# A change to a kernel

A Trainium2 kernel in raw Bass for eight cores. Each change is traced through the code before it is run; then its result is given, and at the end why.

## The inputs

From the reference program:

~~~python
kernel_name = 'mk_audio_tower_d1_tok_audfeat1024_r4_edd173'
~~~

The reference program's inputs, by name, type and shape, before any split over the cores:

~~~text
x: float32 [128, 250, 256]
L0_tok_w: float32 [256, 256]
L0_attn_time_maa_x: float32 [256]
L0_attn_time_maa_wkvrg: float32 [5, 256]
L0_attn_tm_w1: float32 [256, 160]
L0_attn_tm_w2: float32 [5, 32, 256]
L0_attn_time_decay: float32 [256]
L0_attn_td_w1: float32 [256, 64]
L0_attn_td_w2: float32 [64, 256]
L0_attn_time_faaaa: float32 [16, 16]
L0_attn_Wr: float32 [256, 256]
L0_attn_Wk: float32 [256, 256]
L0_attn_Wv: float32 [256, 256]
L0_attn_Wg: float32 [256, 256]
L0_attn_Wo: float32 [256, 256]
L0_attn_ln_w: float32 [256]
L0_attn_ln_b: float32 [256]
L0_ffn_combine_weights: float32 [2048, 8]
L0_ffn_top_idx: int32 [512, 8]
L0_ffn_W1: float32 [8, 256, 1024]
L0_ffn_b1: float32 [8, 1024]
L0_ffn_W2: float32 [8, 1024, 256]
L0_ffn_b2: float32 [8, 256]
~~~

## The kernel

This version passes the check below. Parts that the changes do not touch are left out, as marked.

~~~python
from contextlib import ExitStack
import concourse.bass as bass
from concourse import mybir
F32 = mybir.dt.float32
I32 = mybir.dt.int32
BF16 = mybir.dt.bfloat16
ALU = mybir.AluOpType
ACT = mybir.ActivationFunctionType
AX_X = mybir.AxisListType.X
P = 128
C = 256
NC = C // P
T = 125
B = 128
NCORES = 8
BL = B // NCORES
EPS = 1e-5
SIZES = (4, 4, 4, 4)
NG = len(SIZES)
assert sum(SIZES) == BL
STARTS = tuple(sum(SIZES[:g]) * T for g in range(NG))
GB = max(SIZES)
GT = GB * T
K = 16
HEADS = P // K
LORA = 32
NMIX = 5
DW = 64
UNITS = NC * K
BATCH = 4
BATCHES = UNITS // BATCH
QUAD = 32
PAIR, KV_RING = 2, 2
VREP_RING, RING, RS_RING = 6, 4, 10
assert K % PAIR == VREP_RING % PAIR == 0
MADE = 6
E, CAP, FF, NTOK = 8, 512, 1024, 2048
NF = FF // P
TPE = CAP // P
HALVES = 2
NH = NF // HALVES
W_RING = 2 * HALVES
EARLY = 5
MOE = "moe"
MSEQ = -(-NTOK // T)
MFULL = MSEQ // NCORES
MT = MFULL * T + NTOK - (MSEQ - 1) * T
MTILES = -(-MT // P)
PLACES = 104
PASSES = -(-MT // PLACES)
assert PLACES <= P
assert MSEQ == NCORES * MFULL + 1 and MT <= STARTS[NG - 2]
COL = {"maa_x": 0, "maa": NC, "decay": NC * 6, "u": NC * 7, "ln_w": NC * 8, "ln_b": NC * 9}
NPAR = NC * 10
AHEAD_SLOT = {"tok0": 0, "tok1": 1, "mean": 4, "var": 7}
AHEAD_STEP = {"gate": 3, "cent": 5, "xn": 9, "sx": 10, "xxx": 11}
DIFF_STEP = 26
FRONT_SLOT = {"m": 12, "m4": 18, "td": 17, "ww0": 19, "ww1": 19, "v0": 18, "v1": 19, "k0": 21, "k1": 22, "r0": 24, "r1": 25,
              **{f"delta{c}{f}": (14, 16, 14, 20, 20)[f] for f in range(NMIX) for c in range(NC)}}
RK_LAG, NOW_LAG, OUT_ADD_LAG = 3, 2, 2
PLACES_STEP = {"place": 19, "turn": 24, "take": 26}
MIX_PART = {0: 0, 2: 1, 1: 2, 3: 0, 4: 1}
MIX_AFTER = {3: "td", 4: "v1"}
LOAD_STEP = 10
GATE_SLOT = {"g0": 1, "g1": 2}
RUK_SLOT = {"ruk0": 3, "ruk1": 8}
TABLE_SLOTS = {**{(n, u): name for n in range(NG) for u, name in ((7, "exp"), (12, "tanh"), (20, "exp"), (31, "tanh"))},
               (NG - 1, 4): "gelu", (NG - 1, 8): "exp", (NG - 1, 12): "gelu", (NG - 1, 29): "gelu", (NG - 1, 31): "gelu",
               (NG, 4): "gelu", (NG, 9): "exp", (NG, 11): "gelu", (NG, 28): "exp", (NG, 29): "gelu", (NG + 1, 8): "exp"}
SCAN_SLOT = {"var0": 27}
TAIL_SLOT = {"var1": 9, "out0": 18, "out1": 20}
TAKE_0, TAKE_1 = 23, 7
NORM_STEP, AFFINE_STEP, GATE_STEP = (2, 12), (3, 13), (5, 15)
YLAG = 5
FRONT_BANKS, TAIL_BANKS = 4, 1
NORM_WALK = 2
NORM_SLOT = {"mean": 22, "var": 25, "turn0": 28, "turn1": 29, "turn2": 30}
EXPERT_AT = [(n * UNITS + u) for n, u in ((NG - 1, 4), (NG - 1, 13), (NG - 1, 28), (NG, 5), (NG, 11), (NG, 16), (NG, 21), (NG, 26))]
PICK_LAG, GATHER_LAG, HALF_LAG, OUT_LAG = -4, -2, 2, 4
LISTS_SLOT, SPREAD_SLOT = (3, 6, 8, 10, 13, 15, 18, 20), 0
LOAD_AT = {(1, 3): 0, (1, 13): 1, (1, 23): 2, (3, 1): 3}
SCATTER_SLOT = {6: (0, 1), 10: (2, 3, 4), 14: (5, 6, 7)}
LAST_WALK = NG + 1
def walks():
    def at(g):
        return g if 0 <= g < NG else None
    return [(at(s + 1), at(s + 1), at(s), at(s - 1)) for s in range(-1, NG + 1)]
def due(n, u, lag):
    return [e for e in range(E) if EXPERT_AT[e] + lag == n * UNITS + u]
def pe_uses(kind):
    uses = []
    for n, (ahead, front, scan, tail) in enumerate(walks()):
        stages = {"front": [(front, FRONT_SLOT), (ahead, AHEAD_SLOT), (scan, GATE_SLOT)],
                  "tail": [(tail, TAIL_SLOT), (scan, RUK_SLOT), (scan, SCAN_SLOT)]}[kind]
        uses += ((n, slot, order, use, g) for order, (g, slots) in enumerate(stages) if g is not None
                       for use, slot in slots.items())
        if kind == "front" and n == NORM_WALK:
            uses += [(n, slot, 3, use, MOE) for use, slot in NORM_SLOT.items()]
    if kind == "front":
        for e in range(PASSES * E):
            for order, (use, lag) in enumerate((("gather", GATHER_LAG), ("h0_", 0), ("h1_", HALF_LAG), ("o", OUT_LAG))):
                if e < E:
                    uses.append((*divmod(EXPERT_AT[e] + lag, UNITS), 4 + order, f"{use}{e}", MOE))
                else:
                    uses.append((len(walks()), e, 4 + order, f"{use}{e}", MOE))
    uses.sort()
    return [(n, slot, use, g) for n, slot, _, use, g in uses]
FRONT_TURN = {(use, g): n for n, (_, _, use, g) in enumerate(pe_uses("front"))}
TAIL_TURN = {(use, g): n for n, (_, _, use, g) in enumerate(pe_uses("tail"))}
def value_of(u):
    return u % BATCH * (K // BATCH) + u % K // BATCH
def lora_rows(f, c):
    slab, strip = {0: (0, 0), 2: (0, 1), 1: (0, 2 + c), 3: (1, 2 * c), 4: (1, 2 * c + 1)}[f]
    return slab, slice(strip * LORA, (strip + 1) * LORA)
LORA_STRIPS = (0, 2, 1, 1, 3, 4, 3, 4)
def wait(eng, sem, value):
    if value > 0:
        eng.wait_ge(sem, value)
def tower(nc, d):
    with ExitStack() as ctx:
        def sb(name, shape, dt=F32):
            return ctx.enter_context(nc.sbuf_tensor(name, shape, dt))
        def ps(name):
            return ctx.enter_context(nc.psum_tensor(name, [P, 512], F32))
        def sem(name):
            return ctx.enter_context(nc.semaphore(name))
        w_tok, w_r, w_k, w_v, w_g, w_o = (sb(n, [P, NC, C]) for n in ("w_tok", "w_r", "w_k", "w_v", "w_g", "w_o"))
        tm_w1 = sb("tm_w1", [P, NC, 2 * P])
        tm_w2 = sb("tm_w2", [P, 2, C])
        td_w1 = sb("td_w1", [P, NC, P])
        td_w2 = sb("td_w2", [P, C])
        head_u = sb("head_u", [P, NC, P])
        head_mean = sb("head_mean", [P, P])
        value_sum = sb("value_sum", [P, K // BATCH, QUAD])
        w_v_sum = sb("w_v_sum", [P, NC * NC, HEADS])
        mean_w = sb("mean_w", [P, P])
        eps4 = sb("eps4", [P, 1])
        eps1 = sb("eps1", [P, 1])
        ahead_buf = sb("ahead_buf", [P, 4 * NC * GT])
        def ahead_part(first, chunks):
            return ahead_buf[:, first * GT:(first + chunks) * GT].rearrange("p (c n) -> p c n", n=GT)
        x_in = ahead_part(0, 2 * NC)
        diff, h2 = x_in[:, 0:NC], x_in[:, NC:2 * NC]
        th = cent = ahead_part(2 * NC, NC)
        sq_xxx = ahead_part(3 * NC, NC)
        h_res = sb("h_res", [P, 3, NC, GT])
        rstd = sb("rstd", [P, GT])
        xn = sb("xn", [P, NC, GB, T + 1])
        sx = sb("sx", [P, NC, GT])
        m_buf = sb("m_buf", [P, 3 * GT])
        m_a, m_b, td_h = (m_buf[:, n * GT:(n + 1) * GT] for n in range(3))
        mixed = sb("mixed", [P, 3, NC, GT])
        rk = m_buf[:, 0:NC * GT].rearrange("p (c n) -> p c n", n=GT)
        w_s = sb("w_s", [P, NC, GB, T])
        k_s = sb("k_s", [P, NC, GT])
        r_s = sb("r_s", [P, 2, NC, GB, T])
        v_f = sb("v_f", [P, NC, GT])
        gate = sb("gate", [P, 2, NC, GT])
        y_now = sb("y_now", [P, NC, GT])
        vrep = sb("vrep", [P, VREP_RING, GT])
        kv = sb("kv", [P, KV_RING, PAIR, GT])
        head_to_value = kv[:, KV_RING - 1, PAIR - 1, 0:P]
        state = sb("state", [P, RING, GT + 1])
        rs = sb("rs", [P, RS_RING, GT])
        y = sb("y", [P, NC, GT])
        y_sq = sb("y_sq", [P, NC, GT])
        params = sb("params", [P, NPAR])
        ident = sb("ident", [P, P])
# ... lines 169 to 183 left out
        weights = sb("weights", [P, W_RING, 2 * NC * FF // HALVES])
# ... lines 185 to 189 left out
        same = flat_weights[:, 0:E * TPE * MT // 2].bitcast(BF16).rearrange("p (t n) -> p t n", n=MT)
# ... lines 191 to 195 left out
        W_PART = NC * FF // HALVES
# ... lines 197 to 226 left out
        lists_stored = sem("lists_stored")
        lists_wide = [sem(f"lists_wide{n}") for n in range(E)]
        spread_made = sem("spread_made")
        outputs_padded = sem("outputs_padded")
        scattered = sem("scattered")
        places_moved = sem("places_moved")
        moe_summed = sem("moe_summed")
        moe_stored = sem("moe_stored")
        tok_ready = sem("tok_ready")
        small_ready = sem("small_ready")
        big_ready = sem("big_ready")
        made = sem("made")
        w_v_summed = sem("w_v_summed")
        w_v_ready = sem("w_v_ready")
        front_filled = [sem(f"front_filled{n}") for n in range(FRONT_BANKS)]
        front_read = [sem(f"front_read{n}") for n in range(FRONT_BANKS)]
        tail_filled = [sem(f"tail_filled{n}") for n in range(TAIL_BANKS)]
        tail_read = [sem(f"tail_read{n}") for n in range(TAIL_BANKS)]
        x_loaded = sem("x_loaded")
# ... lines 246 to 273 left out
        out_dram = d["out"].rearrange("(c p) n -> p c n", p=P)
        def place(use, g):
            if (use, g) in FRONT_TURN:
                turn, n = divmod(FRONT_TURN[use, g], FRONT_BANKS)
                return front_bank[n], turn, front_filled[n], front_read[n]
            turn, n = divmod(TAIL_TURN[use, g], TAIL_BANKS)
            return tail_bank[n], turn, tail_filled[n], tail_read[n]
        def bank_of(use, g):
            return place(use, g)[0]
        def read_sem(use, g):
            return place(use, g)[3]
        def free(eng, use, g):
            _, turn, _, read = place(use, g)
            wait(eng, read, turn)
        def filled(eng, use, g):
            _, turn, fill, _ = place(use, g)
            wait(eng, fill, turn + 1)
        def was_read(eng, use, g):
            _, turn, _, read = place(use, g)
            wait(eng, read, turn + 1)
        def cols(g):
            return MT if g == MOE else SIZES[g] * T
        def by_seq(ap):
            return ap.rearrange("p (b t) -> p b t", t=T)
        def moe_cols(g):
            return min(max(MT - STARTS[g], 0), cols(g))
        def stores(count):
            return sum(moe_cols(g) < cols(g) for g in range(max(count, 0)))
        def rows_of(j):
            return min(P, MT - j * P)
        def load_unit(eng, unit):
            e, half = divmod(unit, HALVES)
            for part in range(2):
                eng.dma_start(weights[:, unit % W_RING, part * W_PART:(part + 1) * W_PART],
                              d["W"][e % E, half, :, part * W_PART:(part + 1) * W_PART]) \
                    .then_inc(w_loaded[unit % W_RING], 16)
        def load_lists(eng, e):
            part, at = wide[e % E]
            lists = d["lists"][e % E].rearrange("a n -> (a n)")
            eng.dma_start(part[:, at:at + 2 * MT], lists.unsqueeze(0).to_broadcast([P, 2 * MT])) \
                .then_inc(lists_wide[e % E], 16)
        def if_overflow(engine):
            engine.wait_ge(flag_ready, 1)
            return engine.If(engine.value_load(overflow[0:1, 0:1], min_val=0, max_val=1) > 0)
        block = ctx.enter_context(nc.Block())
        def each_slot(eng_slot):
            for n, stages in enumerate(walks()):
                for u in range(UNITS):
                    eng_slot(n, u, *stages)
        def load_x(eng, g):
            eng.dma_start(x_in[:, :, 0:cols(g)], x_dram[:, :, STARTS[g]:STARTS[g] + cols(g)]).then_inc(x_loaded, 16)
        def load_square(eng, tile, name, done):
            eng.dma_start(tile[:], d[name].rearrange("(c p) n -> p c n", p=P)).then_inc(done, 16)
        SMALL = 2 + 2 + 4
        def x_f(f):
            return mixed[:, MIX_PART[f]]
        def make_diff(engine, g):
            engine.tensor_tensor(diff[:, :, 0:cols(g)], x_in[:, 0:NC, 0:cols(g)], x_in[:, NC:2 * NC, 0:cols(g)],
                                 ALU.subtract).then_inc(diff_ready, 1)
        def add_xn(engine, f, g):
            for c in range(NC):
                was_read(engine, f"delta{c}{f}", g)
                last = engine.tensor_tensor(by_seq(x_f(f)[:, c, 0:cols(g)]), by_seq(x_f(f)[:, c, 0:cols(g)]),
                                            xn[:, c, 0:SIZES[g], 1:T + 1], ALU.add)
            last.then_inc(xf_added[f], 1)
        def normalise(engine, c, g):
            wait(engine, yrstd_ready, g * NC + c + 1)
            engine.tensor_tensor(y[:, c, 0:cols(g)], y[:, c, 0:cols(g)], y_sq[:, c, 0:cols(g)],
                                 ALU.mult).then_inc(yn_ready, 1)
        def apply_gate(engine, c, g):
            wait(engine, affine_ready, g * NC + c + 1)
            was_read(engine, f"g{c}", g)
            engine.tensor_tensor(y[:, c, 0:cols(g)], y[:, c, 0:cols(g)],
                                 gate[:, g % 2, c, 0:cols(g)], ALU.mult).then_inc(z_ready, 1)
        def finish_y(engine, u, g):
            for c in range(NC):
                if u == NORM_STEP[c]:
                    normalise(engine, c, g)
                if u == GATE_STEP[c]:
                    apply_gate(engine, c, g)
        def make_sx(engine, g):
            for c in range(NC):
                last = engine.tensor_tensor(by_seq(sx[:, c, 0:cols(g)]), xn[:, c, 0:SIZES[g], 0:T],
                                            xn[:, c, 0:SIZES[g], 1:T + 1], ALU.subtract)
            last.then_inc(sx_ready, 1)
        @block.sync
        def _(sp):
# ... lines 361 to 367 left out
            load_square(sp, td_w1, "td_w1", small_ready)
            sp.dma_start(td_w2[:], d["td_w2"]).then_inc(small_ready, 16)
            load_square(sp, w_k, "Wk", big_ready)
            load_square(sp, w_r, "Wr", big_ready)
# ... lines 372 to 375 left out
            def spread_values(u, g):
                c, v = u // K, value_of(u)
                if u % K == 0:
                    sp.wait_ge(v_stored[g % 2][c], 16 * (g // 2 + 1))
                wait(sp, kv_ready, g * UNITS + u - VREP_RING + 1)
                rows = d["v_rows"][g % 2, c, v * HEADS:(v + 1) * HEADS, 0:cols(g)]
                at = (g * UNITS + u) % VREP_RING
                sp.dma_start(vrep[:, at, 0:cols(g)], rows.unsqueeze(0).to_broadcast([K, HEADS, cols(g)])) \
                    .then_inc(vrep_loaded[at], 16)
            def slot(n, u, ahead, front, scan, tail):
                if scan is not None:
                    spread_values(u, scan)
                if n == 0 and u == UNITS - 1:
                    sp.wait_ge(pos_ready, 1)
                    for part, source in enumerate((scale8, pos8)):
                        sp.dma_start(d["lists"][:, part, :], source[:]).then_inc(lists_stored, 16)
            each_slot(slot)
            sp.wait_ge(moe_summed, NC)
# ... lines 394 to 396 left out
        def _(pe):
            pe.wait_ge(made, MADE)
            pe.wait_ge(tok_ready, 16)
            def dense(use, g, weights, moving):
                bank, _, fill, _ = place(use, g)
                free(pe, use, g)
                for i in range(NC):
                    last = nc.tensor.matmul(bank[:, 0:cols(g)], weights(i), moving(i)[:, 0:cols(g)],
                                            start=(i == 0), stop=(i == NC - 1))
                last.then_inc(fill, 1)
            def single(use, g, weights, moving):
                bank, _, fill, _ = place(use, g)
                free(pe, use, g)
                nc.tensor.matmul(bank[:, 0:cols(g)], weights, moving[:, 0:cols(g)], start=True, stop=True) \
                    .then_inc(fill, 1)
            def choose_rows():
                pe.wait_ge(picks_made, E + 1)
                for t in range(E * TPE):
                    if t % TPE == 0:
                        pe.wait_ge(same_ready, t // TPE + 1)
                    last = nc.tensor.matmul(y_ps[0:E, 0:MT], row_of[:, t // TPE, :], same[:, t, :],
                                            start=(t == 0), stop=(t == E * TPE - 1))
                last.then_inc(counted, 1)
            def turn_places():
                pe.wait_ge(pos_ready, 1)
                for j in range(MTILES):
                    rows = slice(j * P, j * P + rows_of(j))
                    nc.tensor.transpose(y_ps[0:rows_of(j), j * E:(j + 1) * E], pos8[:, rows], ident[0:E, 0:E])
                at = MTILES * E
                nc.tensor.transpose(y_ps[0:1, at:at + E], most8[:], ident[0:E, 0:E]).then_inc(turned, 1)
            def norm_use(use, g):
                bank, _, fill, _ = place(use, g)
# ... lines 429 to 437 left out
                else:
# ... lines 439 to 441 left out
                    for i in range(NC):
                        last = nc.tensor.transpose(bank[0:rows_of(j), i * P:(i + 1) * P],
                                                   moe_xn[:, i, j * P:j * P + rows_of(j)], ident[:])
                    last.then_inc(fill, 1)
            def gather(e):
                pe.wait_ge(pick_ready, e + 1)
                if e == 0:
                    for j in range(MTILES):
                        was_read(pe, f"turn{j}", MOE)
                bank, _, fill, _ = place(f"gather{e}", MOE)
                free(pe, f"gather{e}", MOE)
                for i in range(NC):
                    for j in range(MTILES):
                        last = nc.tensor.matmul(bank[:, i * PLACES:(i + 1) * PLACES], x_rows[:, j, i * P:(i + 1) * P],
                                                pick[:, e % 2, j, :], start=(j == 0), stop=(j == MTILES - 1))
                last.then_inc(fill, 1)
            def first_layer(e, half):
                unit, use = e * HALVES + half, f"h{half}_{e}"
                pe.wait_ge(w_loaded[unit % W_RING], 32 * (unit // W_RING + 1))
# ... lines 461 to 463 left out
                for n in range(NH):
                    for i in range(NC):
                        last = nc.tensor.matmul(bank[:, n * PLACES:(n + 1) * PLACES],
                                                w1[:, unit % W_RING, i, n * P:(n + 1) * P],
                                                x_got[:, e % 2, i * PLACES:(i + 1) * PLACES],
                                                start=(i == 0), stop=(i == NC - 1))
                last.then_inc(fill, 1)
            def second_layer(e):
                bank, _, fill, _ = place(f"o{e}", MOE)
                free(pe, f"o{e}", MOE)
                for n in range(NF):
                    if n % NH == 0:
                        was_read(pe, f"h{n // NH}_{e}", MOE)
                    unit = e * HALVES + n // NH
                    last = nc.tensor.matmul(bank[0:PLACES, 0:C], hid[:, n, :], w2[:, unit % W_RING, n % NH, :],
                                            start=(n == 0), stop=(n == NF - 1))
                last.then_inc(fill, 1)
            def scatter(e):
                if e == 0:
# ... lines 483 to 493 left out
            def moe_use(use):
                if use in NORM_SLOT:
                    norm_use(use, MOE)
                elif use.startswith("gather"):
                    gather(int(use[6:]))
                elif use.startswith("h"):
                    first_layer(int(use[3:]), int(use[1]))
                else:
                    second_layer(int(use[1:]))
            def front_use(use, g):
                chunk = int(use[-1]) if use[-1].isdigit() else 0
                out = slice(chunk * P, (chunk + 1) * P)
                if use in ("tok0", "tok1"):
                    wait(pe, diff_ready, g + 1)
                    dense(use, g, lambda i: w_tok[:, i, out], lambda i: diff[:, i, :])
                elif use == "mean":
                    wait(pe, h_ready, g + 1)
                    dense(use, g, lambda i: mean_w[:], lambda i: h2[:, i, :])
                elif use == "var":
                    wait(pe, squared, g + 1)
                    dense(use, g, lambda i: mean_w[:], lambda i: sq_xxx[:, i, :])
                elif use in ("m", "m4"):
                    if g == 0 and use == "m":
                        pe.wait_ge(small_ready, 16 * SMALL)
                    wait(pe, xxx_ready, (g + 1) * NC)
                    first = 0 if use == "m" else P
                    dense(use, g, lambda i: tm_w1[:, i, first:first + P], lambda i: sq_xxx[:, i, :])
                elif use.startswith("delta"):
                    chunk, f = int(use[-2]), int(use[-1])
                    out = slice(chunk * P, (chunk + 1) * P)
                    slab, rows = lora_rows(f, chunk)
                    was_read(pe, ("m", "m4")[slab], g)
                    single(use, g, tm_w2[rows, slab, out], (m_a, m_b)[slab][rows])
                elif use == "td":
                    wait(pe, xf_added[0], g + 1)
                    dense(use, g, lambda i: td_w1[:, i, :], lambda i: x_f(0)[:, i, :])
                elif use in ("ww0", "ww1"):
                    was_read(pe, "td", g)
                    rows = slice(chunk * DW, (chunk + 1) * DW)
                    single(use, g, td_w2[rows, out], td_h[rows])
                else:
                    f, weight = {"k": (1, w_k), "v": (2, w_v), "r": (3, w_r), "g": (4, w_g)}[use[0]]
                    wait(pe, xf_added[f], g + 1)
                    if g == 0:
                        pe.wait_ge(big_ready, 16 * 4)
                        if use[0] == "v":
                            pe.wait_ge(w_v_ready, 1)
                    dense(use, g, lambda i: weight[:, i, out], lambda i: x_f(f)[:, i, :])
            def tail_use(use, g):
                c = int(use[-1])
                if use in ("ruk0", "ruk1"):
                    was_read(pe, f"r{c}", g)
                    single(use, g, head_u[:, c, :], rk[:, c, :])
                elif use in ("var0", "var1"):
                    wait(pe, y_squared, g * NC + c + 1)
                    single(use, g, head_mean[:], y_sq[:, c, :])
                else:
                    wait(pe, z_ready, g * NC + NC)
                    dense(use, g, lambda i: w_o[:, i, c * P:(c + 1) * P], lambda i: y[:, i, :])
            def sum_keys(b, g):
                c, j = divmod(b, K // BATCH)
                wait(pe, rs_ready, g * UNITS + (b + 1) * BATCH)
                if j == 0:
                    wait(pe, y_read, g * NC + c)
                for q in range(BATCH):
                    u = b * BATCH + q
                    last = nc.tensor.matmul(y_ps[q * QUAD:(q + 1) * QUAD, 0:cols(g)], value_sum[:, j, :],
                                            rs[:, (g * UNITS + u) % RS_RING, 0:cols(g)], start=(j == 0),
                                            stop=(j == K // BATCH - 1))
                last.then_inc(y_part, 1)
# ... lines 564 to 594 left out
        def _(dve):
# ... lines 596 to 602 left out
            def set_up():
                dve.wait_ge(small_ready, 16 * SMALL)
                dve.wait_ge(params_ready, 16)
                for c in range(NC):
                    u_col = params[:, COL["u"] + c:COL["u"] + c + 1]
                    nc.vector.tensor_scalar(head_u[:, c, :], head_to_value, u_col, None, ALU.mult)
                nc.vector.tensor_scalar(head_mean[:], head_mean[:], 1.0 / K, None, ALU.mult)
                by_head = w_v[:].rearrange("p i (o v h) -> p (i o) h v", o=NC, h=HEADS)
                nc.vector.tensor_reduce(w_v_sum[:], by_head, AX_X, ALU.add).then_inc(w_v_summed, 1)
                dve.wait_ge(w_v_summed, 1)
                for n in range(NC * NC):
                    total = w_v_sum[:, n].unsqueeze(2).to_broadcast([P, HEADS, K])
                    last = nc.vector.scalar_tensor_tensor(by_head[:, n], total, -1.0 / K, by_head[:, n], ALU.mult,
                                                          ALU.add)
                last.then_inc(w_v_ready, 1)
            def compare_lists(first, last_expert):
                if first == 0:
                    dve.wait_ge(lists_ready, 16 * 4)
                    nc.vector.tensor_copy(idx_f[:], idx[:]).then_inc(count_step, 1)
                    dve.wait_ge(count_step, 1)
                for t in range(first * TPE, last_expert * TPE):
                    last = nc.vector.tensor_scalar(same[:, t, :], ids, idx_f[:, t:t + 1], None, ALU.is_equal)
                    if t % TPE == TPE - 1:
                        last.then_inc(same_ready, 1)
            def place_rows():
                dve.wait_ge(counted, 1)
                count = y_ps[0:E, 0:MT]
                nc.vector.memset(ones8, 1.0).then_inc(count_step, 1)
                nc.vector.tensor_tensor(scale8[:], count, own_w, ALU.mult).then_inc(count_step, 1)
                nc.vector.tensor_scalar(present, count, 1.0, None, ALU.min).then_inc(count_step, 1)
                dve.wait_ge(count_step, 4)
                nc.vector.tensor_tensor_scan(places, ones8, present, 0.0, ALU.mult, ALU.add).then_inc(count_step, 1)
# ... lines 635 to 639 left out
            def take_places():
                nc.vector.memset(pos_t[:], -1.0).then_inc(turned_read, 1)
                dve.wait_ge(turned, 1)
                dve.wait_ge(turned_read, 1)
                for j in range(MTILES):
                    rows = rows_of(j)
                    nc.vector.tensor_copy(pos_t[0:rows, j, :], y_ps[0:rows, j * E:(j + 1) * E])
                at = MTILES * E
                nc.vector.tensor_reduce(most[:], y_ps[0:1, at:at + E], AX_X, ALU.max).then_inc(turned_read, 1)
                dve.wait_ge(turned_read, 2)
                nc.vector.tensor_scalar(overflow[:], most[:], float(PLACES), None, ALU.is_gt).then_inc(flag_ready, 1)
            def make_pick(e):
                if e >= 2:
                    filled(dve, f"gather{e - 2}", MOE)
                nc.vector.tensor_tensor(pick[:, e % 2], slots[:, 0:PLACES].unsqueeze(1).to_broadcast([P, MTILES, PLACES]),
                                        pos_t[:, :, e % E:e % E + 1].to_broadcast([P, MTILES, PLACES]),
                                        ALU.is_equal).then_inc(pick_ready, 1)
            def make_spread(e):
                dve.wait_ge(lists_wide[e % E], 16 * (e // E + 1))
                wait(dve, scattered, e - E + 1)
                nc.vector.scalar_tensor_tensor(spread[:, e % E], pos_wide[e % E], slot_col[:],
                                               scale_wide[e % E], ALU.is_equal, ALU.mult) \
                    .then_inc(spread_made, 1)
            def multiply(u, g):
                count = g * UNITS + u
                for unit in range(count, count + PAIR):
                    wait(dve, vrep_loaded[unit % VREP_RING], 16 * (unit // VREP_RING + 1))
                wait(dve, scanned, count + PAIR - KV_RING * PAIR)
                wait(dve, k_placed, g * NC + u // K + 1)
                keys = k_ps[:, 0:cols(g)].unsqueeze(1).to_broadcast([P, PAIR, cols(g)])
                at = count % VREP_RING
                nc.vector.tensor_tensor(kv[:, count // PAIR % KV_RING, :, 0:cols(g)], vrep[:, at:at + PAIR, 0:cols(g)],
                                        keys, ALU.mult).then_inc(kv_ready, PAIR)
# ... lines 673 to 685 left out
            def take_y(c, g):
                wait(dve, y_part, g * BATCHES + (c + 1) * (K // BATCH))
                if g > 0:
                    filled(dve, "out1", g - 1)
                nc.vector.tensor_tensor(y[:, c, 0:cols(g)], y_ps[:, 0:cols(g)], y_now[:, c, 0:cols(g)],
                                        ALU.add).then_inc(y_read, 1)
            def slot(n, u, ahead, front, scan, tail):
                if n == 0 and u == 0:
                    dve.wait_ge(x_loaded, 16)
                    make_diff(nc.vector, 0)
                    compare_lists(0, EARLY)
                if n == 0 and u == AHEAD_STEP["cent"] + 1:
                    compare_lists(EARLY, E)
                if n == 0 and u == FRONT_SLOT["m"]:
                    set_up()
                if n == 0 and u == PLACES_STEP["take"]:
                    take_places()
                if n == NORM_WALK and u == NORM_SLOT["mean"] + 1:
                    filled(dve, "mean", MOE)
                    dve.wait_ge(counted, 1)
                    mean = bank_of("mean", MOE)[:, 0:MT].unsqueeze(1).to_broadcast([P, NC, MT])
                    nc.vector.tensor_tensor(moe_cent, h_moe[:], mean, ALU.subtract).then_inc(read_sem("mean", MOE), 1)
                if n == NORM_WALK and u == NORM_SLOT["var"] + 2:
# ... lines 709 to 737 left out
                if tail is not None:
# ... lines 739 to 743 left out
                    for c in range(NC):
                        use = f"out{c}"
                        if u == TAIL_SLOT[use] + OUT_ADD_LAG:
                            filled(dve, use, g)
                            wait(dve, res_ready, g + 1)
                            first = moe_cols(g)
                            if first:
                                last = nc.vector.tensor_tensor(
                                    h_moe[:, c, STARTS[g]:STARTS[g] + first], bank_of(use, g)[:, 0:first],
                                    h_res[:, g % 3, c, 0:first], ALU.add)
                            if first < cols(g):
                                last = nc.vector.tensor_tensor(
                                    h_res[:, g % 3, c, first:cols(g)], bank_of(use, g)[:, first:cols(g)],
                                    h_res[:, g % 3, c, first:cols(g)], ALU.add)
                            last.then_inc(read_sem(use, g), 1)
                if front is not None:
                    g = front
                    for f in range(NMIX):
                        if u == FRONT_SLOT[f"delta0{f}"] + 1:
                            for c in range(NC):
                                use = f"delta{c}{f}"
                                maa = params[:, COL["maa"] + f * NC + c:COL["maa"] + f * NC + c + 1]
                                filled(dve, use, g)
                                if f in MIX_AFTER:
                                    filled(dve, MIX_AFTER[f], g)
                                nc.vector.scalar_tensor_tensor(x_f(f)[:, c, 0:cols(g)], bank_of(use, g)[:, 0:cols(g)],
                                                               maa, sx[:, c, 0:cols(g)], ALU.add, ALU.mult) \
                                    .then_inc(read_sem(use, g), 1)
                            if g == 0 and f < 3:
                                add_xn(nc.vector, f, g)
                    if g == 0 and u == PLACES_STEP["place"]:
                        place_rows()
                    for c in range(NC):
                        if u == FRONT_SLOT[f"r{c}"] + RK_LAG:
                            use = f"r{c}"
                            wait(dve, r_copied, g * NC + c + 1)
# ... lines 780 to 836 left out
        def _(pool):
# ... lines 838 to 846 left out
            def read_state(u, g):
                wait(pool, scanned, g * UNITS + u + 1)
                if u == 0:
                    wait(pool, r_copied, g * NC + NC)
                wait(pool, y_part, (g * UNITS + u - RS_RING) // BATCH + 1)
                r = r_s[:, g % 2, u // K, 0:SIZES[g]].rearrange("p b t -> p (b t)")
                nc.gpsimd.tensor_tensor(rs[:, (g * UNITS + u) % RS_RING, 0:cols(g)], r,
                                        state[:, u % RING, 0:cols(g)], ALU.mult) \
                    .then_inc(rs_ready, 1)
            def slot(n, u, ahead, front, scan, tail):
# ... lines 857 to 864 left out
                    if u == DIFF_STEP and g + 1 < NG:
                        wait(pool, x_loaded, 16 * (g + 2))
                        make_diff(nc.gpsimd, g + 1)
                    if u == AHEAD_STEP["sx"] and g > 0:
                        wait(pool, xn_ready, g + 1)
                        make_sx(nc.gpsimd, g)
                if front is not None:
                    g = front
                    for f in range(NMIX):
                        if u == FRONT_SLOT[f"delta0{f}"] + 2 and (g > 0 or f >= 3):
                            add_xn(nc.gpsimd, f, g)
            each_slot(slot)
        @block.scalar
        def _(act):
            def tanh_tables():
                nc.scalar.preload_act_table_set("silu_and_others")
            tanh_tables()
            load_square(act, w_tok, "tok_w", tok_ready)
            act.dma_start(params[:], d["params"]).then_inc(params_ready, 16)
# ... lines 884 to 889 left out
            TABLES = {"tanh": "silu_and_others", "exp": "natural_log_exp_and_others", "gelu": "gelu_apprx_tanh_and_others"}
            act.wait_ge(made, MADE)
            def column(name, c):
                return params[:, COL[name] + c:COL[name] + c + 1]
            def inverse_root(out, use, g, eps, done):
                filled(act, use, g)
                nc.scalar.activation(out, bank_of(use, g)[:, 0:cols(g)], ACT.Ln, bias=eps[:]).then_inc(read_sem(use, g), 1)
                was_read(act, use, g)
                nc.scalar.activation(out, out, ACT.Exp, scale=-0.5).then_inc(done, 1)
            def place_keys(c, g):
                was_read(act, f"k{c}", g)
                wait(act, kv_ready, g * UNITS + c * K)
                nc.scalar.copy(k_ps[:, 0:cols(g)], k_s[:, c, 0:cols(g)]).then_inc(k_placed, 1)
            def place_decays(c, g):
                wait(act, decay_ready, g * NC + c + 1)
                wait(act, scanned, g * UNITS + c * K)
                nc.scalar.copy(w_ps[:, 0:cols(g)], w_s[:, c, 0:SIZES[g]].rearrange("p b t -> p (b t)")) \
                    .then_inc(w_placed, 1)
            def square(c, g):
                wait(act, y_read, g * NC + c + 1)
                wait(act, yn_ready, (g - 1) * NC + c + 1)
                nc.scalar.activation(y_sq[:, c, 0:cols(g)], y[:, c, 0:cols(g)], ACT.Square).then_inc(y_squared, 1)
            def take_rows(e):
                use = f"gather{e}"
                filled(act, use, MOE)
                if e >= 2:
                    filled(act, f"h{HALVES - 1}_{e - 2}", MOE)
                nc.scalar.copy(x_got[:, e % 2, :], bank_of(use, MOE)[:, 0:NC * PLACES]).then_inc(read_sem(use, MOE), 1)
            def gelu(e, half):
                use = f"h{half}_{e}"
                filled(act, use, MOE)
                if e > 0:
                    filled(act, f"o{e - 1}", MOE)
                for n in range(half * NH, (half + 1) * NH):
                    at = n % NH * PLACES
                    last = nc.scalar.activation(hid[:, n, :], bank_of(use, MOE)[:, at:at + PLACES], ACT.Gelu_apprx_tanh,
                                                bias=b1[:, e % E, n:n + 1])
                last.then_inc(read_sem(use, MOE), 1)
            def take_outputs(e):
                filled(act, f"o{e}", MOE)
                act.wait_ge(outputs_padded, 1)
                wait(act, scattered, e - E + 1)
                nc.scalar.copy(o_rows[0:PLACES, e % E, :], bank_of(f"o{e}", MOE)[0:PLACES, 0:C]) \
                    .then_inc(read_sem(f"o{e}", MOE), 1)
            def slot(n, u, ahead, front, scan, tail):
# ... lines 935 to 967 left out
                if tail is not None:
# ... lines 969 to 978 left out
                    if u == TAIL_SLOT["out1"] + OUT_ADD_LAG + 1 and moe_cols(g) < cols(g):
# ... lines 980 to 982 left out
                        act.dma_start(out_dram[:, :, STARTS[g] + first:STARTS[g] + cols(g)],
                                      h_res[:, g % 3, :, first:cols(g)]).then_inc(stored, 16)
                if (n, u) in LOAD_AT:
                    unit = LOAD_AT[n, u]
# ... lines 987 to 998 left out
                for e in due(n, u, GATHER_LAG + 1):
                    take_rows(e)
                for half in range(HALVES):
                    for e in due(n, u, half * HALF_LAG + 1):
                        gelu(e, half)
                for e in due(n, u, OUT_LAG + 1):
                    take_outputs(e)
                    for half in range(HALVES):
                        if e + 2 < E:
                            load_unit(act, (e + 2) * HALVES + half)
                if front is not None:
                    g = front
                    for use, to in (("m", m_a), ("m4", m_b), ("td", td_h)):
                        if u == FRONT_SLOT[use] + 1:
                            filled(act, use, g)
                            nc.scalar.activation(to[:, 0:cols(g)], bank_of(use, g)[:, 0:cols(g)], ACT.Tanh) \
                                .then_inc(read_sem(use, g), 1)
                    if u == FRONT_SLOT["ww0"] + 1:
                        if g > 0:
                            wait(act, w_placed, g * NC)
                            wait(act, scanned, (g - 1) * UNITS + K + 1)
                        for c in range(NC):
                            use = f"ww{c}"
                            filled(act, use, g)
                            nc.scalar.activation(w_s[:, c, 0:SIZES[g], 1:T],
                                                 by_seq(bank_of(use, g)[:, 0:cols(g)])[:, :, 1:T],
                                                 ACT.Exp, bias=column("decay", c)).then_inc(read_sem(use, g), 1)
                        for c in range(NC):
                            was_read(act, f"ww{c}", g)
                            nc.scalar.activation(w_s[:, c, 0:SIZES[g], 1:T], w_s[:, c, 0:SIZES[g], 1:T],
                                                 ACT.Exp, scale=-1.0).then_inc(decay_ready, 1)
                    for c in range(NC):
# ... lines 1031 to 1051 left out
                        if u == FRONT_SLOT[use] + 1:
                            wait(act, rs_ready, (g - 1) * UNITS)
                            filled(act, use, g)
                            nc.scalar.copy(r_s[:, g % 2, c, 0:SIZES[g], 1:T],
                                           by_seq(bank_of(use, g)[:, 0:cols(g)])[:, :, 1:T]).then_inc(r_copied, 1)
                if front is not None and u == UNITS - PAIR:
                    place_keys(0, front)
# ... lines 1059 to 1097 left out
def core_sequences():
    rest = list(range(MSEQ, B))
    cores = []
    for j in range(NCORES):
        own = list(range(j * MFULL, (j + 1) * MFULL)) + ([MSEQ - 1] if j == 0 else [])
        cores.append(own + [rest.pop(0) for _ in range(BL - len(own))])
    return cores
def kernel(**inputs):
    import numpy as np
    import concourse.bacc as bacc
    from concourse.bass_utils import run_bass_kernel_spmd
    def get(name):
        return np.asarray(inputs[name])
    def columns(a):
        return a.reshape(-1, P).T
    attn = "L0_attn_"
    idx = get("L0_ffn_top_idx")
    if idx.dtype.itemsize == 8:
        idx = np.ascontiguousarray(idx).view(np.int32).reshape(CAP, E, 2)[:, :, 0]
    own = np.arange(P)
    by_value = np.arange(C).reshape(NC, HEADS, K).transpose(0, 2, 1).reshape(-1)
    shared = {
        "tok_w": get("L0_tok_w"), "Wr": get(attn + "Wr")[:, by_value], "Wk": get(attn + "Wk")[:, by_value], "Wv": get(attn + "Wv")[:, by_value],
        "Wg": get(attn + "Wg")[:, by_value], "Wo": get(attn + "Wo")[by_value], "tm_w1": get(attn + "tm_w1").reshape(C, NMIX, LORA)[:, LORA_STRIPS, :].reshape(C, 2 * P),
        "tm_w2": get(attn + "tm_w2")[LORA_STRIPS, :, :].reshape(2 * P, C), "td_w1": np.tile(get(attn + "td_w1"), (1, P // DW)),
        "td_w2": np.tile(get(attn + "td_w2")[:, by_value], (P // DW, 1)),
        "params": np.concatenate([columns(get(attn + n)) for n in
                                  ("time_maa_x", "time_maa_wkvrg")]
                                 + [columns(get(attn + n).reshape(-1)[by_value]) for n in
                                    ("time_decay", "time_faaaa", "ln_w", "ln_b")], 1),
        "head_block": (own[:, None] % HEADS == own % HEADS).astype(np.float32),
        "head_to_value": (own[:, None] % HEADS == own % HEADS).astype(np.float32),
        "value_sum": (np.arange(QUAD) == np.arange(K // BATCH)[:, None] * HEADS + (own % HEADS)[:, None, None])
        .astype(np.float32).reshape(P, -1),
        "idx": idx.reshape(TPE, P, E).transpose(1, 2, 0).reshape(P, E * TPE),
        "ident": np.eye(P, dtype=np.float32),
        "slots": np.ascontiguousarray(np.broadcast_to(own.astype(np.float32), (P, P))),
        "slot_col": own.astype(np.float32)[:, None],
        "b1": get("L0_ffn_b1").reshape(E, NF, P).transpose(2, 0, 1).reshape(P, E * NF),
        "b2": get("L0_ffn_b2"),
# ... lines 1138 to 1142 left out
    x, weights = get("x"), get("L0_ffn_combine_weights")
# ... lines 1144 to 1157 left out
    d = {name[3:]: nc.dram_tensor(name, a.shape, mybir.dt.from_np(a.dtype), kind="ExternalInput").ap()
         for name, a in in_maps[0].items()}
    d["v_rows"] = nc.dram_tensor("v_rows", (2, NC, P, GT), F32, kind="Internal").ap()
    d["lists"] = nc.dram_tensor("lists", (E, 2, MT), F32, kind="Internal").ap()
    d["out"] = nc.dram_tensor("out", (C, BL * T), F32, kind="ExternalOutput").ap()
# ... lines 1163 to 1169 left out
~~~

## The check

Each version is built for the chip and then run in the instruction-level simulator with its race detector on. The run must end, and the outputs must be finite and agree with the reference within bounds. A version can fail by a data race, a semaphore race, a deadlock, NaN or inf, wrong values, a read of memory that it has not written, or a refusal by the build. The simulator fills memory that was never written with NaN and refuses most reads of bytes that still belong to an earlier tile. The race detector takes semaphore waits and drains, with what follows from them, as order. Queue order serves between TensorE's matmuls and transposes, except in the row-tile case below; on another engine it does not order a compute instruction's write after an earlier compute instruction's read, whatever the distance. It also counts as data races, when nothing orders them, two engines on one PSUM bank and 32-partition quadrant, reads included; two matmuls from different row tiles of one tiling mode into one bank and quadrant; and two Pool instructions in which different Q7 cores both read or both write the same 16 partitions, the cores being counted from each operand's start partition. A wait on an engine's compute instruction covers its earlier compute instructions. Most reads of SBUF or PSUM bytes last written under another tensor's name are refused, padding included.

## Change 1, to the kernel above

~~~diff
--- before.py
+++ after.py
@@ -1,4 +1,5 @@
 from contextlib import ExitStack
+from itertools import count
 import concourse.bass as bass
 from concourse import mybir
 F32 = mybir.dt.float32
@@ -55,8 +56,8 @@
 AHEAD_SLOT = {"tok0": 0, "tok1": 1, "mean": 4, "var": 7}
 AHEAD_STEP = {"gate": 3, "cent": 5, "xn": 9, "sx": 10, "xxx": 11}
 DIFF_STEP = 26
-FRONT_SLOT = {"m": 12, "m4": 18, "td": 17, "ww0": 19, "ww1": 19, "v0": 18, "v1": 19, "k0": 21, "k1": 22, "r0": 24, "r1": 25,
-              **{f"delta{c}{f}": (14, 16, 14, 20, 20)[f] for f in range(NMIX) for c in range(NC)}}
+FRONT_SLOT = {"ma": 12, "mb": 13, "mc": 18, "td": 17, "ww0": 20, "ww1": 20, "v0": 18, "v1": 19, "k0": 21, "k1": 22, "r0": 24, "r1": 25,
+              **{f"delta{f}{c}": (14, 16, 15, 19, 23)[f] for f in range(NMIX) for c in range(NC)}}
 RK_LAG, NOW_LAG, OUT_ADD_LAG = 3, 2, 2
 PLACES_STEP = {"place": 19, "turn": 24, "take": 26}
 MIX_PART = {0: 0, 2: 1, 1: 2, 3: 0, 4: 1}
@@ -72,6 +73,7 @@
 TAKE_0, TAKE_1 = 23, 7
 NORM_STEP, AFFINE_STEP, GATE_STEP = (2, 12), (3, 13), (5, 15)
 YLAG = 5
+M_USES = ("ma", "mb", "mc")
 FRONT_BANKS, TAIL_BANKS = 4, 1
 NORM_WALK = 2
 NORM_SLOT = {"mean": 22, "var": 25, "turn0": 28, "turn1": 29, "turn2": 30}
@@ -109,10 +111,9 @@
 TAIL_TURN = {(use, g): n for n, (_, _, use, g) in enumerate(pe_uses("tail"))}
 def value_of(u):
     return u % BATCH * (K // BATCH) + u % K // BATCH
-def lora_rows(f, c):
-    slab, strip = {0: (0, 0), 2: (0, 1), 1: (0, 2 + c), 3: (1, 2 * c), 4: (1, 2 * c + 1)}[f]
-    return slab, slice(strip * LORA, (strip + 1) * LORA)
-LORA_STRIPS = (0, 2, 1, 1, 3, 4, 3, 4)
+LORA_STRIPS = ((0, 2), (1, 3), (4, 4))
+def lora_part(f):
+    return next((part, strips.index(f)) for part, strips in enumerate(LORA_STRIPS) if f in strips)
 def wait(eng, sem, value):
     if value > 0:
         eng.wait_ge(sem, value)
@@ -125,9 +126,9 @@
         def sem(name):
             return ctx.enter_context(nc.semaphore(name))
         w_tok, w_r, w_k, w_v, w_g, w_o = (sb(n, [P, NC, C]) for n in ("w_tok", "w_r", "w_k", "w_v", "w_g", "w_o"))
-        tm_w1 = sb("tm_w1", [P, NC, 2 * P])
-        tm_w2 = sb("tm_w2", [P, 2, C])
-        td_w1 = sb("td_w1", [P, NC, P])
+        tm_w1 = sb("tm_w1", [P, NC, len(LORA_STRIPS) * DW])
+        tm_w2 = sb("tm_w2", [P, len(LORA_STRIPS), C])
+        td_w1 = sb("td_w1", [P, NC, DW])
         td_w2 = sb("td_w2", [P, C])
         head_u = sb("head_u", [P, NC, P])
         head_mean = sb("head_mean", [P, P])
@@ -147,10 +148,10 @@
         rstd = sb("rstd", [P, GT])
         xn = sb("xn", [P, NC, GB, T + 1])
         sx = sb("sx", [P, NC, GT])
-        m_buf = sb("m_buf", [P, 3 * GT])
-        m_a, m_b, td_h = (m_buf[:, n * GT:(n + 1) * GT] for n in range(3))
+        m_parts = sb("m_parts", [P, len(LORA_STRIPS), GT // 2])
+        td_h = sb("td_h", [P, GT // 2])
         mixed = sb("mixed", [P, 3, NC, GT])
-        rk = m_buf[:, 0:NC * GT].rearrange("p (c n) -> p c n", n=GT)
+        rk = sb("rk", [P, NC, GT])
         w_s = sb("w_s", [P, NC, GB, T])
         k_s = sb("k_s", [P, NC, GT])
         r_s = sb("r_s", [P, 2, NC, GB, T])
@@ -233,6 +234,7 @@
         moe_summed = sem("moe_summed")
         moe_stored = sem("moe_stored")
         tok_ready = sem("tok_ready")
+        strips_done = sem("strips_done")
         small_ready = sem("small_ready")
         big_ready = sem("big_ready")
         made = sem("made")
@@ -324,7 +326,7 @@
             eng.dma_start(x_in[:, :, 0:cols(g)], x_dram[:, :, STARTS[g]:STARTS[g] + cols(g)]).then_inc(x_loaded, 16)
         def load_square(eng, tile, name, done):
             eng.dma_start(tile[:], d[name].rearrange("(c p) n -> p c n", p=P)).then_inc(done, 16)
-        SMALL = 2 + 2 + 4
+        SMALL = 4 + 4
         def x_f(f):
             return mixed[:, MIX_PART[f]]
         def make_diff(engine, g):
@@ -332,7 +334,7 @@
                                  ALU.subtract).then_inc(diff_ready, 1)
         def add_xn(engine, f, g):
             for c in range(NC):
-                was_read(engine, f"delta{c}{f}", g)
+                was_read(engine, f"delta{f}{c}", g)
                 last = engine.tensor_tensor(by_seq(x_f(f)[:, c, 0:cols(g)]), by_seq(x_f(f)[:, c, 0:cols(g)]),
                                             xn[:, c, 0:SIZES[g], 1:T + 1], ALU.add)
             last.then_inc(xf_added[f], 1)
@@ -409,6 +411,29 @@
                 free(pe, use, g)
                 nc.tensor.matmul(bank[:, 0:cols(g)], weights, moving[:, 0:cols(g)], start=True, stop=True) \
                     .then_inc(fill, 1)
+            pairs = count(1)
+            def dense_halves(use, g, weights, moving):
+                bank, _, fill, _ = place(use, g)
+                free(pe, use, g)
+                half = cols(g) // 2
+                for i in range(NC):
+                    for h in range(2):
+                        last = nc.tensor.matmul(bank[h * DW:(h + 1) * DW, 0:half], weights(i),
+                                                moving(i)[:, h * half:(h + 1) * half], start=(i == 0), stop=(i == NC - 1))
+                last.then_inc(fill, 1)
+            def paired(name, g, weights, moving, height, first):
+                half = cols(g) // 2
+                for c in range(NC):
+                    free(pe, f"{name}{c}", g)
+                for turn in range(2):
+                    for c in range(NC):
+                        bank, _, fill, _ = place(f"{name}{c}", g)
+                        h = (c + turn) % 2
+                        rows = slice(h * DW + first, h * DW + first + height)
+                        nc.tensor.matmul(bank[:, h * half:(h + 1) * half], weights[rows, c * P:(c + 1) * P],
+                                         moving[rows, 0:half], start=True, stop=True)                             .then_inc(fill if turn else strips_done, 1)
+                    if turn == 0:
+                        pe.wait_ge(strips_done, NC * next(pairs))
             def choose_rows():
                 pe.wait_ge(picks_made, E + 1)
                 for t in range(E * TPE):
@@ -512,25 +537,25 @@
                 elif use == "var":
                     wait(pe, squared, g + 1)
                     dense(use, g, lambda i: mean_w[:], lambda i: sq_xxx[:, i, :])
-                elif use in ("m", "m4"):
-                    if g == 0 and use == "m":
+                elif use in M_USES:
+                    if g == 0 and use == "ma":
                         pe.wait_ge(small_ready, 16 * SMALL)
                     wait(pe, xxx_ready, (g + 1) * NC)
-                    first = 0 if use == "m" else P
-                    dense(use, g, lambda i: tm_w1[:, i, first:first + P], lambda i: sq_xxx[:, i, :])
+                    first = M_USES.index(use) * DW
+                    dense_halves(use, g, lambda i: tm_w1[:, i, first:first + DW], lambda i: sq_xxx[:, i, :])
                 elif use.startswith("delta"):
-                    chunk, f = int(use[-2]), int(use[-1])
-                    out = slice(chunk * P, (chunk + 1) * P)
-                    slab, rows = lora_rows(f, chunk)
-                    was_read(pe, ("m", "m4")[slab], g)
-                    single(use, g, tm_w2[rows, slab, out], (m_a, m_b)[slab][rows])
+                    if chunk == 0:
+                        f = int(use[-2])
+                        part, strip = lora_part(f)
+                        was_read(pe, M_USES[part], g)
+                        paired(f"delta{f}", g, tm_w2[:, part, :], m_parts[:, part, :], LORA, strip * LORA)
                 elif use == "td":
                     wait(pe, xf_added[0], g + 1)
-                    dense(use, g, lambda i: td_w1[:, i, :], lambda i: x_f(0)[:, i, :])
+                    dense_halves(use, g, lambda i: td_w1[:, i, :], lambda i: x_f(0)[:, i, :])
                 elif use in ("ww0", "ww1"):
-                    was_read(pe, "td", g)
-                    rows = slice(chunk * DW, (chunk + 1) * DW)
-                    single(use, g, td_w2[rows, out], td_h[rows])
+                    if chunk == 0:
+                        was_read(pe, "td", g)
+                        paired("ww", g, td_w2, td_h, DW, 0)
                 else:
                     f, weight = {"k": (1, w_k), "v": (2, w_v), "r": (3, w_r), "g": (4, w_g)}[use[0]]
                     wait(pe, xf_added[f], g + 1)
@@ -696,7 +721,7 @@
                     compare_lists(0, EARLY)
                 if n == 0 and u == AHEAD_STEP["cent"] + 1:
                     compare_lists(EARLY, E)
-                if n == 0 and u == FRONT_SLOT["m"]:
+                if n == 0 and u == FRONT_SLOT["ma"]:
                     set_up()
                 if n == 0 and u == PLACES_STEP["take"]:
                     take_places()
@@ -759,9 +784,9 @@
                 if front is not None:
                     g = front
                     for f in range(NMIX):
-                        if u == FRONT_SLOT[f"delta0{f}"] + 1:
+                        if u == FRONT_SLOT[f"delta{f}0"] + 1:
                             for c in range(NC):
-                                use = f"delta{c}{f}"
+                                use = f"delta{f}{c}"
                                 maa = params[:, COL["maa"] + f * NC + c:COL["maa"] + f * NC + c + 1]
                                 filled(dve, use, g)
                                 if f in MIX_AFTER:
@@ -871,7 +896,7 @@
                 if front is not None:
                     g = front
                     for f in range(NMIX):
-                        if u == FRONT_SLOT[f"delta0{f}"] + 2 and (g > 0 or f >= 3):
+                        if u == FRONT_SLOT[f"delta{f}0"] + 2 and (g > 0 or f >= 3):
                             add_xn(nc.gpsimd, f, g)
             each_slot(slot)
         @block.scalar
@@ -1008,10 +1033,11 @@
                             load_unit(act, (e + 2) * HALVES + half)
                 if front is not None:
                     g = front
-                    for use, to in (("m", m_a), ("m4", m_b), ("td", td_h)):
+                    for use, to in (*((use, m_parts[:, part, :]) for part, use in enumerate(M_USES)), ("td", td_h[:])):
                         if u == FRONT_SLOT[use] + 1:
+                            half = cols(g) // 2
                             filled(act, use, g)
-                            nc.scalar.activation(to[:, 0:cols(g)], bank_of(use, g)[:, 0:cols(g)], ACT.Tanh) \
+                            nc.scalar.activation(to[:, 0:half], bank_of(use, g)[:, 0:half], ACT.Tanh) \
                                 .then_inc(read_sem(use, g), 1)
                     if u == FRONT_SLOT["ww0"] + 1:
                         if g > 0:
@@ -1118,8 +1144,9 @@
     by_value = np.arange(C).reshape(NC, HEADS, K).transpose(0, 2, 1).reshape(-1)
     shared = {
         "tok_w": get("L0_tok_w"), "Wr": get(attn + "Wr")[:, by_value], "Wk": get(attn + "Wk")[:, by_value], "Wv": get(attn + "Wv")[:, by_value],
-        "Wg": get(attn + "Wg")[:, by_value], "Wo": get(attn + "Wo")[by_value], "tm_w1": get(attn + "tm_w1").reshape(C, NMIX, LORA)[:, LORA_STRIPS, :].reshape(C, 2 * P),
-        "tm_w2": get(attn + "tm_w2")[LORA_STRIPS, :, :].reshape(2 * P, C), "td_w1": np.tile(get(attn + "td_w1"), (1, P // DW)),
+        "Wg": get(attn + "Wg")[:, by_value], "Wo": get(attn + "Wo")[by_value], "td_w1": get(attn + "td_w1"),
+        "tm_w1": get(attn + "tm_w1").reshape(C, NMIX, LORA)[:, LORA_STRIPS, :].reshape(C, -1),
+        "tm_w2": get(attn + "tm_w2")[np.tile(LORA_STRIPS, (1, P // DW)), :, :].reshape(-1, C),
         "td_w2": np.tile(get(attn + "td_w2")[:, by_value], (P // DW, 1)),
         "params": np.concatenate([columns(get(attn + n)) for n in
                                   ("time_maa_x", "time_maa_wkvrg")]
~~~

### Trace

**Step 1. The diff, in order.**
- `from itertools import count` is new at module level.
- `FRONT_SLOT`: m/m4 become ma 12, mb 13, mc 18. ww moves 19→20, delta2 14→15, delta3 20→19, delta4 20→23. Keys become `delta{f}{c}`.
- `M_USES`, `LORA_STRIPS = ((0,2),(1,3),(4,4))` and `lora_part` are new.
- SBUF: tm_w1 [P,2,192], tm_w2 [P,3,256], td_w1 [P,2,64]; m_buf goes; m_parts [P,3,250], td_h [P,250] and a separate rk arrive.
- Semaphore `strips_done` is new. `SMALL` is still 8.
- PE gains `dense_halves` and `paired`; the second chunk of each delta and ww is empty.
- DVE, Pool and ACT take the new names; the tanh covers `half` columns. Host arrays are repacked.

**Step 2. Host layout against the tiles.** `np.tile(LORA_STRIPS, (1, 2))` is (3,4): [0,2,0,2], [1,3,1,3], [4,4,4,4]. Indexing and reshape give 3·128 = 384 rows by C, which fills [P,3,C]. Row h·64 + strip·32 of part holds mix f, and `rows` is `h * DW + first` with first = strip·32. For tm_w1, (C,3,2,32) becomes (C,192); part p starts at 64p, which is `M_USES.index(use) * DW`. f=3 gives part 1, strip 1; f=4 gives part 2, strip 0. td_w1 is (C,64). The layouts agree.

**Step 3. Does `dense_halves` compute every token?** cols is 500 and half is 250. h=0 writes partitions 0–63 from tokens 0–249; h=1 writes 64–127 from 250–499. Each i=0 matmul has start=True. Can the second start clear the first half's bits? The Trainium skill's PSUM page says the cleared zero region is the bank times the quadrants written, so h=0 clears quadrants 0–1 and h=1 clears 2–3. The i=1 matmuls then add in both. All use 128 rows, so these are column tiles on disjoint partitions. The last matmul signals `fill`, and matmuls complete in program order. ACT reads all 128 partitions and 250 columns, all written.

**Step 4. `paired` and row tiles.** For delta0: turn 0, c=0 uses rows 0–31 into bank A columns 0–249; c=1 uses rows 64–95 into bank B columns 250–499. Turn 1 swaps them: rows 64–95 into A 250–499, rows 0–31 into B 0–249. Two row tiles do hit one bank, which queue order does not cover. Between them stands `pe.wait_ge(strips_done, NC * next(pairs))`: both turn-0 matmuls increment, the first call waits for 2, the second 4. There are 6 calls per group and 4 groups, so the last waits for 48 after exactly 48 increments. No later increment exists before each wait passes, so it is unambiguous. Turn 1's start=True clears bits, not data, and nothing accumulates there.

For ww the height is 64: rows 0–63 and 64–127, with the same pattern. Weight rows and moving rows match. Starts 0, 32, 64, 96 with height 32, or 0, 64 with height 64, are tile positions. Output width is 128 partitions by 250 fp32, inside one bank.

**Step 5. Fill and read counts.** Each delta or ww bank gets one `fill`, at turn 1, and each has one reader increment. Do both chunks sit next to each other in `pe_uses`? Sorting by slot, order, name gives delta00, delta01; delta20, delta21; and so on, with MOE uses at order 4 after them. Filling the second early at the first's turn therefore skips no other bank use. Both `free` waits precede any write.

**Step 6. Can the new bank order form a cycle?** Ordinary walk: ma mb d00 d01 d20 d21 d10 d11 td mc v0 d30 d31 v1 ww0 ww1 k0 k1 d40 d41 r0 r1. d20 and d21 wait for ma and mb, read by ACT in slots 13 and 14. d10 waits for d00, DVE slot 15. td waits for d20, DVE 16. d31 waits for td, ACT 18. v1 waits for mc, ACT 19, whose tanh needs only mc. ww1 waits for d30, DVE 20, which needs delta3 and td filled, both earlier on PE. d40 waits for ww0, ACT 21; its `scanned` wait is older work and comes a slot later than before.

Walk 3 adds h0_1 at 13, h1_1 at 15, o1 at 17. d21 then waits for h0_1, gelu in ACT 14. o1 waits for h1_1, ACT 16. d31 waits for o1, `take_outputs` in ACT 18. Walk 2 puts the MOE mean after k1; d41 waits for k0, and r1 waits for mean, DVE 23. None of the printed readers depends on a later PE use. The k/v reader lines are left out.

**Step 7. Mixed buffers.** Parts: f0 and f3 share 0, f2 and f4 share 1. Delta3 now writes in DVE slot 20; `MIX_AFTER[3]` is td, and filled(td) closes the x_f(0) reads. Delta4 at DVE slot 24 waits for filled(v1), after both reads of x_f(2). Pool adds follow at 21 and 25, each behind `was_read`. The gate matmuls wait for `xf_added[4]` in the next walk's slots 1–2, still later than 25.

Does the later Pool read of xn (slot 25 rather than 22) meet the next xn write? That write follows var on PE, which follows g1, which waited for `xf_added[4]`. The same chain covers sx, whose next writer is Pool itself or follows that chain.

**Step 8. Reuse of the new tiles.** m_parts for g+1 is written after filled(ma/mb/mc, g+1); deltas of g precede that on PE. td_h likewise after td. rk for g is written after `r_copied`, which follows r(g) on PE, later than ruk0 and ruk1 of g-1 in slots 3 and 8. No old name for m_buf remains in printed lines. sq_xxx is last read by mc at 18, as m4 was, before the next square.

**Step 9. Names, tables, first reads.** `count` in `stores`, `multiply` and `place_rows` is local, so it does not disturb the PE's `count(1)`. "mc" ends in a non-digit, giving chunk 0. SMALL still counts eight loads: the changed tensors are the same names. Tanh runs in slots 13, 14, 18, 19, before the exp table at 20; ww exp runs at 21.

**Step 10. Space.** m_buf's 6000 bytes give way to 3000 + 1000 + 4000; weights change by −512 + 1024 − 512. Growth is 2000 bytes per partition. The full total cannot be formed because declarations are left out. That remains the open point, with left-out lines that might name an old key.

**Step 11. Forecast.** No fault follows from the printed lines. The riskiest new access is turn 1 of `paired`, another row tile into the same bank; `pe.wait_ge(strips_done, NC * next(pairs))` closes it. The forecast is a pass, with some doubt over space.

Verdict before the run: it passes the check (chance of passing: 83 in 100).

### Result

The version passed the check. It also gave the right result on a Trainium2 chip.

## Why change 1 passed

A near version failed with a data race:

~~~text
PsumBankConflict: PSUM bank conflict (core 0): PE WRITE(front3) and the earlier PE WRITE(front3) both use PSUM bank 3, partitions 0-31, and nothing orders them: the earlier instruction is PE instruction #50 and engine PE is only synchronized with PE instructions through #44. PSUM collision: two Tensor Engine matmuls from different row tiles (stationary operands at SBUF partitions 64 and 0, tiling mode 32x128) write the same PSUM bank quadrant (partitions 0-127 and 0-127) without ordering. The PE array runs different row tiles of one tiling mode concurrently; on trn2 this is NRT error 1004 (PSUM_COLLISION) at 4 or more fp32 columns per matmul and silently wrong sums at 1-2 columns.
[cut]
~~~

From that version to this one:

~~~diff
--- before.py
+++ after.py
@@ -1,3 +1,4 @@
 from contextlib import ExitStack
+from itertools import count
 import concourse.bass as bass
 from concourse import mybir
@@ -234,4 +235,5 @@
         moe_stored = sem("moe_stored")
         tok_ready = sem("tok_ready")
+        strips_done = sem("strips_done")
         small_ready = sem("small_ready")
         big_ready = sem("big_ready")
@@ -410,4 +412,5 @@
                 nc.tensor.matmul(bank[:, 0:cols(g)], weights, moving[:, 0:cols(g)], start=True, stop=True) \
                     .then_inc(fill, 1)
+            pairs = count(1)
             def dense_halves(use, g, weights, moving):
                 bank, _, fill, _ = place(use, g)
@@ -423,11 +426,13 @@
                 for c in range(NC):
                     free(pe, f"{name}{c}", g)
-                for n, (c, h) in enumerate(((0, 0), (1, 1), (1, 0), (0, 1))):
-                    bank, _, fill, _ = place(f"{name}{c}", g)
-                    rows = slice(h * DW + first, h * DW + first + height)
-                    last = nc.tensor.matmul(bank[:, h * half:(h + 1) * half], weights[rows, c * P:(c + 1) * P],
-                                            moving[rows, 0:half], start=True, stop=True)
-                    if n >= NC:
-                        last.then_inc(fill, 1)
+                for turn in range(2):
+                    for c in range(NC):
+                        bank, _, fill, _ = place(f"{name}{c}", g)
+                        h = (c + turn) % 2
+                        rows = slice(h * DW + first, h * DW + first + height)
+                        nc.tensor.matmul(bank[:, h * half:(h + 1) * half], weights[rows, c * P:(c + 1) * P],
+                                         moving[rows, 0:half], start=True, stop=True)                             .then_inc(fill if turn else strips_done, 1)
+                    if turn == 0:
+                        pe.wait_ge(strips_done, NC * next(pairs))
             def choose_rows():
                 pe.wait_ge(picks_made, E + 1)
~~~

`paired` is the fragile place. For a delta, each of two banks receives two matmuls from different row tiles, for example rows 0-31 and 64-95 for delta0, on all 128 partitions. The Trainium skill's PSUM page says that row tiles may not write one bank at the same time, and the check excludes them from queue order.

Turn 0 puts the two row tiles into different banks. Both of its matmuls increment `strips_done`, and `pe.wait_ge(strips_done, NC * next(pairs))` holds turn 1 until both are done. Six calls in each of four groups give 24 waits, for 2, 4, up to 48, and each total is met only by its own pair.

The near version issued `((0, 0), (1, 1), (1, 0), (0, 1))` with no wait. Its second and third matmuls are adjacent and both write chunk 1's bank, from rows at 64 and then at 0. The message names partitions 64 and 0, mode 32x128 and bank 3. Counting front uses from tok0 puts delta01 in bank 3, so the pair is likely delta01's two halves. PE was synchronized only through #44, short of the earlier write #50.

`dense_halves` needs no such wait: its halves use all 128 rows and write disjoint quadrants.

The trace in hindsight. Step 4 decided it: it named the row-tile reuse of one bank and the wait that orders it, and its 48 recounts. One side detail is false: step 5's "with MOE uses at order 4 after them". The norm uses carry order 3 and the expert uses orders 4 to 7; adjacency of the chunk pairs still holds. The result settles step 10's doubt over space and step 6's over the k/v readers, both of which rested on left-out lines.

To carry over. When a matmul is split into row strips that share PSUM banks, check that a completed semaphore wait or an explicit drain, not alternation or queue order, separates the writes of two row tiles of one tiling mode to one bank and quadrant, and that a wait's count rises with every call.
